# A change to a kernel

A Trainium2 kernel in Tile. Each change is traced through the code before it is run; then its result is given, and at the end why.

## The inputs

From the reference program:

~~~python
kernel_name = 'mk_decoder_preln_d4_seqx_r8_42da43'
~~~

The reference program's inputs, by name, type and shape:

~~~text
x: float32 [128, 64, 128]
ctx_1024: float32 [128, 64, 128]
mask_Bx1xSxS2_bf0: bool [128, 1, 64, 64]
L0_attn_Wq: float32 [128, 128]
L0_attn_Wk: float32 [128, 128]
L0_attn_Wv: float32 [128, 128]
L0_attn_Wo: float32 [128, 128]
L0_attn_bo: float32 [128]
L0_attn_Aq: float32 [16, 128]
L0_attn_Bq: float32 [128, 16]
L0_attn_Ak: float32 [16, 128]
L0_attn_Bk: float32 [128, 16]
L0_attn_Av: float32 [16, 128]
L0_attn_Bv: float32 [128, 16]
L0_attn_Ao: float32 [16, 128]
L0_attn_Bo: float32 [128, 16]
L0_xattn_w_q: float32 [128, 128]
L0_xattn_b_q: float32 [128]
L0_xattn_w_k: float32 [128, 128]
L0_xattn_b_k: float32 [128]
L0_xattn_w_v: float32 [128, 128]
L0_xattn_b_v: float32 [128]
L0_xattn_w_o: float32 [128, 128]
L0_xattn_b_o: float32 [128]
L0_ffn_gate_weight: float32 [64, 128]
L0_ffn_e_bias: float32 [64]
L0_ffn_w1: float32 [64, 64, 128]
L0_ffn_w2: float32 [64, 128, 64]
L0_ffn_w3: float32 [64, 64, 128]
L0_ffn_shared_gate: float32 [128, 128]
L0_ffn_shared_up: float32 [128, 128]
L0_ffn_shared_down: float32 [128, 128]
L1_attn_qkv_w: float32 [384, 128]
L1_attn_qkv_b: float32 [384]
L1_attn_proj_w: float32 [128, 128]
L1_attn_proj_b: float32 [128]
L1_attn_rel_pos_emb: float32 [255, 128]
L1_xattn_Wq: float32 [128, 128]
L1_xattn_bq: float32 [128]
L1_xattn_Wk: float32 [128, 128]
L1_xattn_bk: float32 [128]
L1_xattn_Wv: float32 [128, 128]
L1_xattn_bv: float32 [128]
L1_xattn_gamma: float32 [128]
L1_xattn_beta: float32 [128]
L1_ffn_w_gate: float32 [512, 128]
L1_ffn_w_up: float32 [512, 128]
L1_ffn_w_down: float32 [128, 512]
L2_attn_wq: float32 [128, 128]
L2_attn_wk: float32 [32, 128]
L2_attn_wv: float32 [32, 128]
L2_attn_wo: float32 [128, 128]
L2_xattn_wq: float32 [128, 128]
L2_xattn_wk: float32 [128, 128]
L2_xattn_wv: float32 [128, 128]
L2_xattn_wo: float32 [128, 128]
L2_xattn_bo: float32 [128]
L2_ffn_gate_w: float32 [16, 128]
L2_ffn_up_w: float32 [16, 512, 128]
L2_ffn_up_b: float32 [16, 512]
L2_ffn_gw: float32 [16, 512, 128]
L2_ffn_gb: float32 [16, 512]
L2_ffn_down_w: float32 [16, 128, 512]
L2_ffn_down_b: float32 [16, 128]
L2_ffn_sh_gate_w: float32 [256, 128]
L2_ffn_sh_up_w: float32 [256, 128]
L2_ffn_sh_down_w: float32 [128, 256]
L3_attn_Wq: float32 [128, 128]
L3_attn_bq: float32 [128]
L3_attn_Wk: float32 [8, 128]
L3_attn_Wv: float32 [8, 128]
L3_attn_bv: float32 [8]
L3_attn_Wo: float32 [128, 128]
L3_attn_bo: float32 [128]
L3_xattn_wq_w: float32 [128, 128]
L3_xattn_wq_b: float32 [128]
L3_xattn_wk_w: float32 [128, 128]
L3_xattn_wk_b: float32 [128]
L3_xattn_wv_w: float32 [128, 128]
L3_xattn_wv_b: float32 [128]
L3_xattn_wo_w: float32 [128, 128]
L3_xattn_wo_b: float32 [128]
L3_xattn_ln_g: float32 [128]
L3_xattn_ln_b: float32 [128]
L3_ffn_Wq: float32 [128, 128]
L3_ffn_Wk: float32 [128, 128]
L3_ffn_Wv: float32 [128, 128]
L3_ffn_Wo: float32 [128, 128]
L3_ffn_g1: float32 [128]
L3_ffn_b1: float32 [128]
L3_ffn_g2: float32 [128]
L3_ffn_b2: float32 [128]
L3_ffn_Wg: float32 [128, 8]
L3_ffn_W1: float32 [8, 128, 64]
L3_ffn_W2: float32 [8, 64, 128]
~~~

## The kernel

This version passes the check below. Parts that the changes do not touch are left out, as marked.

~~~python
from contextlib import ExitStack
import numpy as np
import concourse.bass as bass
import concourse.tile as tile
from concourse import mybir
F32 = mybir.dt.float32
BF16 = mybir.dt.bfloat16
I32 = mybir.dt.int32
U32 = mybir.dt.uint32
U8 = mybir.dt.uint8
AF = mybir.ActivationFunctionType
ALU = mybir.AluOpType
AX = mybir.AxisListType
PSUM = bass.MemoryType.PSUM
DRAM = bass.MemoryType.DRAM
P = 128
S = 64
H = 16
HD = 8
G = 4
W = G * P
# ... lines 22 to 24 left out
RSQRT8 = float(np.float32(1.0) / np.float32(np.sqrt(8.0)))
# ... lines 26 to 37 left out
ROWS = [
# ... lines 39 to 42 left out
def bc(ap, axis, n):
    v = ap.unsqueeze(axis)
    shape = list(v.shape)
    shape[axis] = n
    return v.broadcast_to(shape)
class Decoder:
    def __init__(self, ctx, tc, t, out, nt):
        self.tc, self.nc, self.t, self.out = tc, tc.nc, t, out
        self.nt, self.ng = nt, nt // G
# ... lines 52 to 55 left out
        self.dram = pool(name="dram", bufs=1, space=DRAM)
# ... lines 57 to 63 left out
        self.causal = consts[:, 256:320]
        self.causal_t = consts[:, 320:384]
        self.spread_sum = consts[:, 384:448].rearrange("p (j f) -> p j f", f=32)
        self.lower8 = consts[:, 448:512].rearrange("p (a b) -> p a b", b=8)
        self.iota = consts[:, 512:640]
# ... lines 69 to 75 left out
        with tc.tile_pool(name="consts_h", bufs=1) as hp:
# ... lines 77 to 108 left out
        self.qx = [c.tile([P, 8, W], F32, name=f"qx{i}") for i in range(2)]
# ... lines 110 to 116 left out
        with tc.tile_pool(name="rows", bufs=1) as rp:
            rows = rp.tile([len(ROWS), P], F32, name="rows")
            nc.sync.dma_start(out=rows, in_=t["rows"])
            rows3 = self.three(rows, c, "rows3")
        self.row3 = {k: rows3[:, i * P : (i + 1) * P] for i, k in enumerate(ROWS)}
        self.tables = []
    def three(self, rows, pool, name):
        nc = self.nc
        k, n = rows.shape
        with self.tc.tile_pool(name=f"{name}_t", bufs=1) as tp:
            h = tp.tile([k, 3, n], BF16, name=f"{name}_h")
            r = tp.tile([k, n], F32, name=f"{name}_r")
            nc.vector.tensor_copy(h[:, 0, :], rows)
            nc.vector.tensor_tensor(out=r, in0=rows, in1=h[:, 0, :], op=ALU.subtract)
            nc.vector.tensor_copy(h[:, 1, :], r)
            nc.vector.tensor_tensor(out=r, in0=r, in1=h[:, 1, :], op=ALU.subtract)
            nc.vector.tensor_copy(h[:, 2, :], r)
            there = self.dram.tile([3, k, n], BF16, name=f"{name}_d")
            nc.sync.dma_start(out=there.rearrange("i k n -> k i n"), in_=h)
# ... lines 136 to 143 stand in the diff
        src = self.t["x"] if src is None else src
        self.load_rows(self.x[:, g * G : (g + 1) * G, :], src, g)
    def weight(self, name, pool):
        w = pool.tile([P, P], F32, name=f"{name}_sb")
        self.nc.sync.dma_start(out=w, in_=self.t[name])
        return w
    def stats(self, src):
# ... lines 151 to 153 left out
        for i in range(G):
            nc.vector.bn_stats(st[:, i, :], src[:, i, :])
# ... lines 156 to 161 left out
    def norm_act(self, dst, src, stats):
# ... lines 163 to 168 left out
        for i in range(G):
            nc.scalar.activation(
                dst[:, i, :], src[:, i, :], AF.Identity, bias=nb[:, i : i + 1],
                scale=rs[:, i : i + 1],
            )
    def norm(self, dst, src, stats=None):
        mv, rs = self.stats(src) if stats is None else stats
        for i in range(G):
            self.nc.vector.tensor_scalar(
                out=dst[:, i, :], in0=src[:, i, :], scalar1=mv[:, i, 0:1],
                scalar2=rs[:, i : i + 1], op0=ALU.subtract, op1=ALU.mult,
            )
    def turned(self, src, pool, tag, scale=None, bias=None, name="xT"):
        nc = self.nc
        ps = self.misc.tile([P, W], F32, tag="misc", name=f"ps_{name}")
        for i in range(G):
            nc.tensor.transpose(ps[:, i * P : (i + 1) * P], src[:, i, :], self.ident)
        dst = pool.tile([P, W], F32, tag=tag, name=name)
        if scale is None and bias is None:
            nc.scalar.copy(dst, ps)
        else:
            nc.scalar.activation(
                dst, ps, AF.Identity, bias=0.0 if bias is None else bias,
# ... lines 192 to 212 stand in the diff
            ]
            at = lambda i: groups[i] if 0 <= i < ng else None
            do = lambda f, i: f(groups[i]) if 0 <= i < ng else None
            unit = lambda u: at(u // 2)
            nu = 2 * ng
            for q in groups[-self.ng :]:
# ... lines 219 to 239 stand in the diff
                linear = now and now["kind"] == "linear"
                if odd:
# ... lines 242 to 247 stand in the diff
                    if not linear:
                        do(self.measured, e + 3)
                hooked("a", u)
# ... lines 251 to 259 left out
                if odd:
                    do(self.finished, e - 1)
                    if linear:
                        do(self.normed, e + 3)
                    do(self.projected, e + 2)
                    do(self.biased, e + 2)
# ... lines 266 to 275 left out
    def place(self):
        return self.pS.tile([P, 512], F32, tag="ps", name="ps")
# ... lines 278 to 292 left out
    def normed(self, q):
        g = q["g"]
        q["xn"] = self.gp.tile([P, G, P], F32, tag="xn", name="xn", bufs=self.kept)
        norm = self.norm_act if q.get("norm") == "act" else self.norm
# ... lines 297 to 304 left out
    def biased(self, q):
        if q.get("bo") is not None:
            g = q["g"]
            xg = self.x[:, g * G : (g + 1) * G, :]
            self.nc.gpsimd.tensor_tensor(out=xg, in0=xg, in1=bc(q["bo"], 1, G), op=ALU.add)
    def turned_in(self, q):
        ps = self.place()
# ... lines 312 to 316 left out
        if q.get("affine") is not None:
            scale, bias = q["affine"]
# ... lines 319 to 323 left out
    def projected(self, q):
        nc = self.nc
        linear = q["kind"] == "linear"
        kx, qx = self.kx[q["n"] % 2], self.qx[q["n"] % 2]
        for k, src, bias, scale in (
            ("k", q["srcT"], q.get("bk"), 1.0),
            ("q", q["xT"], q.get("bq"), q["scale"] if q.get("mask") == "bias" else 1.0),
        ):
            ps = self.place()
            nc.tensor.matmul(ps, lhsT=q["w"][k], rhs=src, start=True, stop=True)
            dst = self.gp.tile([P, W], F32, tag=f"{k}T", name=f"{k}T")
            if bias is None:
                nc.scalar.activation(dst, ps, AF.Copy, scale=scale)
            else:
                nc.scalar.activation(dst, ps, AF.Identity, bias=bias, scale=scale)
            q[f"{k}T"] = dst
        q["kx"], q["qx"] = kx, qx
        if not linear:
            for h in range(4):
                nc.sync.dma_start(out=kx[h::4, h, :], in_=q["kT"][h::4, :])
# ... lines 344 to 350 stand in the diff
        ps = self.place().rearrange("p (s f) -> p s f", f=S)
        wv = q["w"]["v"].rearrange("p (i n) -> p i n", i=2)
        bv3 = q.get("bv3")
        if bv3 is not None:
            for i in range(2):
                nc.tensor.matmul(
                    ps[i * S : (i + 1) * S].rearrange("p s (j d) -> p s j d", d=8),
                    lhsT=self.ones3[:, 0:S],
                    rhs=bc(bv3.rearrange("k (j i d) -> k i j d", i=2, d=8)[:, i], 1, 2 * G),
                    start=True, stop=False,
                )
        for s in range(2 * G):
            for i in range(2):
                nc.tensor.matmul(
                    ps[i * S : (i + 1) * S, s, :],
                    lhsT=q["srcT"][:, s * S : (s + 1) * S], rhs=wv[:, i, :],
                    start=bv3 is None, stop=bv3 is None or s == 2 * G - 1,
                )
        src = ps
        if q["kind"] == "guarded":
            lo = self.gp.tile([P, 2 * G, S], F32, tag="vlo", name="vlo", bufs=1)
            nc.vector.tensor_scalar_min(lo, ps, 0.0)
            src = self.gp.tile([P, 2 * G, S], F32, tag="vg", name="vg", bufs=1)
# ... lines 374 to 376 left out
        for i in range(2):
            o = slice(i * S, (i + 1) * S)
            dst = vx[o].rearrange("p s (e j) f -> p (s e) (j f)", j=2)
            dst = dst.rearrange("p n (a d) -> p n a d", d=8)[:, :, i : i + 7 : 6, :]
# ... lines 381 to 386 left out
    def maxima(self, u, q):
# ... lines 388 to 390 left out
        mask = q.get("mask")
        t0 = (u % 2) * 2 * P
        qT, kx = q["qT"], q["kx"]
        ps = [self.place() for r in range(4)]
# ... lines 395 to 443 left out
    def weights(self, u, i, q):
        nc = self.nc
        mask, scale = q.get("mask"), q["scale"]
        t0 = (u % 2) * 2 * P + i * P
        kT, qx = q["kT"], q["qx"]
        st = self.pT.tile([P, 2, 512], F32, tag="st", name="st")
        softmax = q["kind"] != "linear"
# ... lines 451 to 494 left out
        if not softmax:
            pa, pb = [
                self.gp.tile([P, 4, P], F32, tag=f"p{k}", name=f"p{k}", bufs=3) for k in range(2)
# ... lines 498 to 509 left out
        nc.scalar.activation(p, s0, AF.Exp, scale=1.0 if mask == "bias" else scale)
# ... lines 511 to 537 left out
    def divide(self, u, q):
# ... lines 539 to 549 left out
        nc.scalar.activation(r, den, AF.Ln, bias=self.tiny if q["kind"] == "guarded" else 0.0)
        nc.scalar.activation(r, r, AF.Exp, scale=-1.0)
# ... lines 552 to 556 left out
        nc.vector.scalar_tensor_tensor(
            out=cx, in0=num, scalar=-1.0, in1=e, op0=ALU.mult, op1=ALU.mult
        )
    def finished(self, q):
        nc = self.nc
        cxT = q["cxT"]
        if "o" not in q["w"]:
            q["finish"](q, cxT)
            return
        bo3 = q.get("bo3")
        py = self.place().rearrange("p (i d) -> p i d", d=P)
        if bo3 is not None:
            nc.tensor.matmul(py, lhsT=self.ones3, rhs=bc(bo3, 1, G), start=True, stop=False)
        for i in range(G):
            nc.tensor.matmul(
                py[:, i, :], lhsT=cxT[:, i * P : (i + 1) * P], rhs=q["w"]["o"],
                start=bo3 is None, stop=bo3 is None or i == G - 1,
            )
        q["finish"](q, py)
# ... lines 576 to 594 stand in the diff
    def add_y(self, g, y):
        xg = self.x[:, g * G : (g + 1) * G, :]
# ... lines 597 to 614 stand in the diff
            nc.tensor.matmul(ps, lhsT=a[:, i, :], rhs=b[:, i, :], start=True, stop=True)
            nc.vector.scalar_tensor_tensor(
                out=w[k], in0=ps, scalar=1.0 / 16, in1=w[k], op0=ALU.mult, op1=ALU.add
# ... lines 618 to 623 stand in the diff
        )
    def l0_xattn(self, wp):
        w = self.qkvo(["L0_xattn_w_q", "L0_xattn_w_k", "L0_xattn_w_v", "L0_xattn_w_o"], wp)
        v = self.vec
        return dict(
            w=w, source="ctx", finish=self.add_to_x, bq=v["L0_xattn_b_q"], bk=v["L0_xattn_b_k"],
            bo=self.output_bias("L0_xattn_b_o", wp, w, v["L0_xattn_b_v"]),
            mask="causal", scale=RSQRT8, kind="softmax", norm="act",
        )
    def l1_attn(self, wp):
        nc = self.nc
# ... lines 635 to 661 stand in the diff
        nc.vector.tensor_copy(top, bias_t)
# ... lines 663 to 676 stand in the diff
        nc.gpsimd.tensor_tensor(out=z, in0=z, in1=bc(gamma, 1, G), op=ALU.mult)
        nc.gpsimd.tensor_tensor(out=z, in0=z, in1=bc(beta, 1, G), op=ALU.add)
        xg = self.x[:, g * G : (g + 1) * G, :]
        nc.gpsimd.tensor_tensor(out=xg, in0=xg, in1=z, op=ALU.add)
    def l1_xattn(self, wp):
        nc = self.nc
        w = self.qkvo(["L1_xattn_WqT", "L1_xattn_WkT", "L1_xattn_WvT"], wp)
        heads = self.dram.tile([self.nt * 2, H, S * HD], F32, name="l1x_heads")
        rows = heads.rearrange("s h (r d) -> (s h r) d", d=P)
        def load(q):
            g = q["g"]
            q["z"] = self.zp.tile([P, G, P], F32, tag="z", name="z")
            nc.scalar.dma_start(
                out=q["z"], in_=rows[g * W : (g + 1) * W, :].rearrange("(t p) d -> p t d", p=P)
            )
        def add(q):
            nc.gpsimd.tensor_tensor(out=q["z"], in0=q["z"], in1=q["xn"], op=ALU.add)
        def measure(q):
            q["z_stats"] = self.stats(q["z"])
        def last(q):
# ... lines 697 to 703 stand in the diff
                    cols = self.consts[:, 4 * r + d : 4 * r + d + P : 4]
                    for i in range(G):
                        nc.tensor.matmul(
# ... lines 707 to 709 left out
                nc.scalar.copy(zh[:, :, 4 * r : 4 * r + 4], ps.rearrange("h d q -> h q d"))
            for i in range(G):
                k = 2 * (g * G + i)
                nc.scalar.dma_start(
                    out=heads[k : k + 2].rearrange("s h n -> h s n"),
                    in_=zh[i * 32 : (i + 1) * 32 : 2].rearrange("h (s q) d -> h s (q d)", s=2),
                )
        return dict(
            hooks={("b", 4): load, ("a", 5): add, ("b", 5): measure, ("b", 6): last},
            w=w, source="ctx", finish=finish, bq=self.vec["L1_xattn_bq"],
            bk=self.vec["L1_xattn_bk"], bv3=self.row3["L1_xattn_bv"], kind="guarded", scale=1.0,
# ... lines 721 to 726 left out
    def l2_xattn(self, wp):
        w = self.qkvo(["L2_xattn_wqT", "L2_xattn_wkT", "L2_xattn_wvT", "L2_xattn_woT"], wp)
        return dict(
            w=w, source="ctx", finish=self.add_to_x, bo=self.output_bias("L2_xattn_bo", wp), scale=RSQRT8,
            kind="softmax",
        )
    def l3_attn(self, wp):
        w = self.qkvo(["L3_attn_WqT", "L3_attn_WkT", "L3_attn_WvT", "L3_attn_WoT"], wp)
        return dict(
            w=w, source="self", finish=self.add_to_x, bq=self.vec["L3_attn_bq"],
            bo=self.output_bias("L3_attn_bo", wp, w, self.vec["L3_attn_bv"]),
            scale=RSQRT8, kind="softmax",
        )
    def l3_xattn(self, wp):
        nc = self.nc
        w = self.qkvo(["L3_xattn_wqT", "L3_xattn_wkT", "L3_xattn_wvT", "L3_xattn_woT"], wp)
        def finish(q, y):
# ... lines 744 to 749 left out
        return dict(
            w=w, source="ctx", finish=finish, bq=self.vec["L3_xattn_wq_b"],
            bk=self.vec["L3_xattn_wk_b"], bv3=self.row3["L3_xattn_wv_b"],
            bo3=self.row3["L3_xattn_wo_b"], scale=1.0 / dk, kind="linear",
            hooks={("b", 4): last},
        )
    def l3_inner(self, wp):
        w = self.qkvo(["L3_ffn_Wq", "L3_ffn_Wk", "L3_ffn_Wv", "L3_ffn_Wo"], wp)
        def finish(q, y):
# ... lines 759 to 771 left out
        nc.vector.tensor_reduce(part, w, AX.XY, ALU.add, apply_absolute_value=True)
        ps = pp.tile([P, 1], F32, tag="qps", name="qps")
        nc.tensor.matmul(ps, lhsT=self.onesq, rhs=part, start=True, stop=True)
# ... lines 775 to 792 left out
        top = self.sm.tile([P, n], F32, name=f"top{n}")
        nc.vector.tensor_reduce(top, src, AX.X, ALU.max, apply_absolute_value=True)
# ... lines 795 to 811 left out
    def l1_ffn(self):
        nc, tc = self.nc, self.tc
        F = self.t["L1_ffn_wgT"].shape[-1]
        NC = F // P
        with ExitStack() as c:
# ... lines 817 to 821 left out
            with tc.tile_pool(name="l1f_wp", bufs=2, space=PSUM) as pp:
# ... lines 823 to 876 left out
    def l3(self):
        nc, tc = self.nc, self.tc
        E, NC = 8, 4
        v = self.vec
        self.x1 = self.dram.tile([self.ng, P, G, P], F32, name="x1")
        with tc.tile_pool(name="l3x_z", bufs=2) as zp:
            self.zp = zp
            self.chain("l3", [self.l3_attn, self.l3_xattn, self.l3_inner])
        with ExitStack() as c:
# ... lines 886 to 898 left out
            for g in range(self.ng):
                xo = sp.tile([P, G, P], F32, tag="xo", name="xo")
                nc.sync.dma_start(out=xo, in_=self.x1[g])
                xg = self.x[:, g * G : (g + 1) * G, :]
# ... lines 903 to 914 left out
                sel = self.top_of_eight(gt, 2, sp)
# ... lines 916 to 924 left out
                py = pY.tile([P, G, P], F32, tag="py", name="py")
# ... lines 926 to 950 left out
    def top_of_eight(self, v, k, pool):
# ... lines 952 to 957 left out
        nc.vector.tensor_tensor(out=eq, in0=eq, in1=bc(self.lower8, 1, n), op=ALU.mult)
# ... lines 959 to 962 left out
        nc.vector.tensor_reduce(rank, gt, AX.X, ALU.add)
        nc.vector.tensor_single_scalar(out=rank, in_=rank, scalar=float(k), op=ALU.is_lt)
        return rank
    def gather(self, dst, table, idx):
        self.nc.gpsimd.indirect_dma_start(
            out=dst, out_offset=None, in_=table,
            in_offset=bass.IndirectOffsetOnAxis(ap=idx, axis=0),
            bounds_check=table.shape[0] - 1, oob_is_err=True,
        )
    def scatter_add(self, table, src, idx):
        self.nc.gpsimd.indirect_dma_start(
            out=table, out_offset=bass.IndirectOffsetOnAxis(ap=idx, axis=0),
# ... lines 975 to 981 stand in the diff
        tables = [self.dram.tile([nt * P + P, P], F32, name=f"l0_rows_y{i}") for i in range(2)]
        turned = self.dram.tile([self.ng, P, W], F32, name="l0_turned")
        with ExitStack() as c:
            pool = lambda *a, **k: c.enter_context(tc.tile_pool(*a, **k))
            ip = pool(name="l0f_i", bufs=1)
            idx = ip.tile([P, E], I32, name="l0_idx")
            sel = ip.tile([P, nt, E], BF16, name="l0_sel")
# ... lines 989 to 997 stand in the diff
        eb = pool.tile([P, E], F32, name="eb", bufs=1)
        nc.sync.dma_start(out=eb, in_=self.t["L0_ffn_e_bias"].partition_broadcast(P))
        order = pool.tile([P, 8, 8], F32, name="order", bufs=1)
        nc.vector.tensor_scalar(
            out=order, in0=self.lower8, scalar1=1.0, scalar2=-0.5, op0=ALU.mult, op1=ALU.add
# ... lines 1003 to 1007 left out
        nc.sync.dma_start(out=rows_n[nt * P :, :], in_=z)
        for table in tables:
            nc.sync.dma_start(out=table[nt * P :, :], in_=z[:, 0:P])
        def put(q, ps):
            q["ex"] = pool.tile([P, G, E], F32, tag="ex", name="ex")
            nc.scalar.activation(
                q["ex"], ps.rearrange("p (t e) -> p t e", e=E), AF.Exp, scale=-1.0
            )
            g = q["g"]
            for table in tables:
                nc.sync.dma_start(
                    out=table[g * W : (g + 1) * W, :].rearrange("(t p) d -> p t d", p=P),
# ... lines 1020 to 1030 stand in the diff
        def biased(q):
            s, ex = q["sr"][:, :, 0:E], q["ex"]
            op(ex, ex, s, ALU.mult)
            nc.gpsimd.tensor_scalar(
                out=ex, in0=ex, scalar1=-1.0, scalar2=2.0, op0=ALU.mult, op1=ALU.add
            )
            op(s, s, ex, ALU.mult)
            q["sfc"] = pool.tile([P, G, E], F32, tag="sfc", name="sfc", bufs=3)
            op(q["sfc"], s, bc(eb, 1, G), ALU.add)
# ... lines 1040 to 1042 left out
        def pairs(q):
# ... lines 1044 to 1051 left out
        def groups(q):
            q["gs"] = pool.tile([P, G * NG], F32, tag="gs", name="gs")
            nc.vector.tensor_reduce(q["gs"], q["two"], AX.X, ALU.max)
# ... lines 1055 to 1061 stand in the diff
            nc.scalar.activation(q["cmp"], q["cmp"], AF.Sign)
        def best(q):
            cmp = q["cmp"].rearrange("p t a b -> p (t a) b")
# ... lines 1065 to 1069 left out
            op(v, v, bc(gm, 2, 8), ALU.mult)
        def choose(q):
            sfc = q["sfc"]
            rest = q["rest"] = pool.tile([P, G, E], F32, tag="rest", name="rest")
            for i in range(G):
                top = self.sm.tile([P, 8], F32, name="top8")
                nc.vector.max(out=top, in_=sfc[:, i, :])
# ... lines 1077 to 1089 stand in the diff
            )
        def total(q):
            g = q["g"]
            sm = self.sm.tile([P, G], F32, name="wsum")
            nc.vector.tensor_reduce(sm, q["rest"], AX.X, ALU.add)
            nc.vector.tensor_scalar_add(sm, sm, 1e-20)
            nc.vector.reciprocal(sm, sm)
            nc.vector.tensor_scalar_mul(q["sr"][:, :, E], sm, 2.5)
            nc.scalar.dma_start(
                out=rows_n[g * W : (g + 1) * W, P:].rearrange("(t p) e -> p t e", p=P),
# ... lines 1100 to 1109 stand in the diff
        n = E // 2
        r = cp.tile([P, n, P + 4], BF16, name="l0_r")
        for k in range(0, E, 16):
            ps = self.tile_ranks(sel, range(k, k + 16), pC, "big")
            dst = r[:, k // 2 : k // 2 + 8, 0:P]
            if k % 32 == 0:
                nc.scalar.copy(dst, ps)
            else:
                nc.vector.tensor_copy(dst, ps)
        ps = pR.tile([P, 2, 512], F32, tag="row", name="first_ps")[:, 0, 0:n]
        nc.tensor.matmul(ps, lhsT=self.tiles_before, rhs=r[:, :, P - 1], start=True, stop=True)
# ... lines 1121 to 1126 left out
        nc.vector.tensor_copy(r[:, :, P + 2 : P + 4], bc(self.tile_row, 1, n))
# ... lines 1128 to 1130 left out
        def find(e):
# ... lines 1132 to 1139 left out
            both = pR.tile([P, 2, 512], F32, tag="row", name="row")
# ... lines 1141 to 1164 left out
    def l0_experts(self, sel, idx, rows_n, tables, turned, E, F):
        nc, tc = self.nc, self.tc
        B = 8
        with ExitStack() as c:
# ... lines 1169 to 1179 left out
            with tc.tile_pool(name="l0e_pc", bufs=2, space=PSUM) as pC:
# ... lines 1181 to 1184 left out
            pS = pool(name="l0e_ps", bufs=1, space=PSUM)
# ... lines 1186 to 1190 left out
                    ps = pS.tile([P, W], F32, tag="ps", name="ps_g")
# ... lines 1192 to 1195 left out
                    ps = pS.tile([P, W], F32, tag="ps", name="ps_u")
# ... lines 1197 to 1199 left out
                    ps = pS.tile([P, G, P], F32, tag="ps", name="ps_y")
# ... lines 1201 to 1207 left out
            weights, pairs = {}, [dict() for j in range(n)]
            def load(b):
                e = b * B
                w1 = wp.tile([P, B, F], F32, tag="w1", name="w1")
                nc.sync.dma_start(out=w1, in_=self.t["L0_ffn_w1T"][:, e : e + B, :])
                w3 = wp.tile([P, B, F], F32, tag="w3", name="w3")
                nc.sync.dma_start(out=w3, in_=self.t["L0_ffn_w3T"][:, e : e + B, :])
                w2 = wp.tile([P, B // 2, P], F32, tag="w2", name="w2")
                nc.sync.dma_start(out=w2, in_=self.t["L0_ffn_w2T"][:, e // 2 : (e + B) // 2, :])
                weights[b] = w1, w3, w2
            def fetch(j):
# ... lines 1219 to 1224 left out
            def turn(j):
# ... lines 1226 to 1231 left out
            def hidden(j):
# ... lines 1233 to 1243 left out
                nc.vector.tensor_tensor(out=h, in0=ph[:, 1, :], in1=h, op=ALU.mult)
            def result(j):
                q = pairs[j]
                w2 = weights[2 * j // B][2]
                py = pY.tile([P, 2, 512], F32, tag="py", name="py")[:, :, 0:P]
                for k in range(2):
                    f = slice(k * F, (k + 1) * F)
                    nc.tensor.matmul(
                        py[:, k, :], lhsT=q["h"][f, :], rhs=w2[f, j % (B // 2), :],
                        start=True, stop=True,
                    )
                for k in range(2):
                    e, xe = 2 * j + k, q["xe"][k]
                    y = sp.tile([P, P], F32, tag=f"y{k}", name=f"y{k}")
                    nc.vector.tensor_scalar(
                        out=y, in0=py[:, k, :], scalar1=xe[:, P + e : P + e + 1],
                        scalar2=xe[:, P + E : P + E + 1], op0=ALU.mult, op1=ALU.mult,
                    )
# ... lines 1262 to 1279 stand in the diff
        nc, tc, nt = self.nc, self.tc, self.nt
        E, NSH = 16, 2
        cap = -(-nt * P // E) * 2
        nb = cap // P
        rows_n = self.dram.tile([nt * P, P + E], F32, name="l2_rows_n")
        rows_x = self.dram.tile([nt * P, P], F32, name="l2_rows_x")
        turned = self.dram.tile([self.ng, P, W], F32, name="l2_turned")
        with ExitStack() as c:
            pool = lambda *a, **k: c.enter_context(tc.tile_pool(*a, **k))
            ip = pool(name="l2f_i", bufs=1)
            idx = ip.tile([P, E, nb], I32, name="l2_idx")
            sc = ip.tile([P, nt, E], F32, name="l2_sc")
            with tc.tile_pool(name="l2f_a", bufs=2) as ap:
                def put(q, ps):
                    g = q["g"]
# ... lines 1295 to 1301 stand in the diff
                out=rows_n[:, P : P + E].rearrange("(t p) e -> p t e", p=P), in_=sc
            )
            rp = pool(name="l2f_r", bufs=1)
            rs = pool(name="l2f_s", bufs=2)
            pR = pool(name="l2f_pr", bufs=1, space=PSUM)
            with ExitStack() as c1:
                pool1 = lambda *a, **k: c1.enter_context(tc.tile_pool(*a, **k))
                find = self.l2_places(sc, idx, cap, nb, E, rp, rs, pR, pool1)
                self.l2_shared(turned, rows_x, NSH)
# ... lines 1311 to 1317 stand in the diff
        def measure(q):
            g = q["g"]
            q["stats"] = self.stats(self.x[:, g * G : (g + 1) * G, :])
        def norm(q):
            g = q["g"]
            q["fn"] = pool.tile([P, G, P], F32, tag="fn", name="fn")
            self.norm_act(q["fn"], self.x[:, g * G : (g + 1) * G, :], q["stats"])
            nc.scalar.dma_start(
                out=rows_n[g * W : (g + 1) * W, 0:P].rearrange("(t p) d -> p t d", p=P), in_=q["fn"]
            )
        def turn(q):
            ps = self.place()
            for i in range(G):
                nc.tensor.transpose(ps[:, i * P : (i + 1) * P], q["fn"][:, i, :], self.ident)
            q["fT"] = pool.tile([P, W], F32, tag="fT", name="fT")
            nc.scalar.copy(q["fT"], ps)
            nc.scalar.dma_start(out=turned[q["g"]], in_=q["fT"])
        def score(q):
            g = q["g"]
            ps = self.place()[:, 0 : G * ne]
            for i in range(G):
                nc.tensor.matmul(
                    ps[:, i * ne : (i + 1) * ne], lhsT=q["fT"][:, i * P : (i + 1) * P], rhs=wgate,
# ... lines 1341 to 1347 stand in the diff
            pool = lambda *a, **k: c.enter_context(tc.tile_pool(*a, **k))
            wp = pool(name="l2h_w", bufs=1)
            sp = pool(name="l2h_s", bufs=2)
            pH = pool(name="l2h_p", bufs=2, space=PSUM)
# ... lines 1352 to 1357 left out
            for g in range(self.ng):
                xT = sp.tile([P, W], F32, tag="xT", name="xT", bufs=3)
                nc.sync.dma_start(out=xT, in_=turned[g])
                hT = sp.tile([P, NSH, W], F32, tag="hT", name="hT")
                for k in range(NSH):
                    f = slice(k * P, (k + 1) * P)
                    ps = pH.tile([P, W], F32, tag="ph", name="ps_g")
                    nc.tensor.matmul(ps, lhsT=wsg[:, f], rhs=xT, start=True, stop=True)
                    sg = sp.tile([P, W], F32, tag="sg", name="sg")
# ... lines 1367 to 1372 left out
                py = pH.tile([P, G, P], F32, tag="py", name="py", bufs=1)
# ... lines 1374 to 1384 left out
    def l2_places(self, sc, idx, cap, nb, E, cp, sp, pR, open_pool):
# ... lines 1386 to 1391 left out
        ps = pC.tile([P, 8, P], F32, tag="big", name="ps_scT")
# ... lines 1393 to 1426 left out
        ps = count(ALU.is_gt, pack[:, 0:1])
        nc.vector.tensor_copy(pack[:, 1:2], ps)
        there = self.dram.tile([E, 2], F32, name="l2_thr")
# ... lines 1430 to 1454 left out
        before = pC.tile([P, E // 2], F32, tag="cnt", name="lvl_before")
        nc.tensor.matmul(before, lhsT=self.tiles_before, rhs=last, start=True, stop=True)
# ... lines 1457 to 1467 left out
        ps = pool.tile([P, n // 2, P], F32, tag=tag, name="tile_ranks")
# ... lines 1469 to 1478 left out
        ps = pool.tile([P, n], F32, tag=tag, name="first_ps")
        nc.tensor.matmul(ps, lhsT=self.tiles_before, rhs=last, start=True, stop=True)
# ... lines 1481 to 1502 left out
                ps = pool.tile([P, 2, 130], F32, tag=f"row{i}", name="row")
# ... lines 1504 to 1516 left out
    def l2_experts(self, idx, rows_n, rows_x, cap, nb, E, find):
        nc, tc = self.nc, self.tc
        F = self.t["L2_ffn_gwT"].shape[-1]
        NC = F // P
        HB = min(nb, 4)
        with ExitStack() as c:
# ... lines 1523 to 1534 left out
            with tc.tile_pool(name="l2e_b", bufs=1) as bp:
# ... lines 1536 to 1539 left out
            for e in range(E):
# ... lines 1541 to 1548 left out
                for b in range(0, nb, HB):
# ... lines 1550 to 1559 left out
                    for f in range(NC):
# ... lines 1561 to 1569 left out
                        nc.scalar.activation(sg, pg, AF.Silu, bias=gb[:, e, f : f + 1])
                        nc.vector.scalar_tensor_tensor(
                            out=hT[:, f, :, :], in0=pu, scalar=ub[:, e, f : f + 1], in1=sg,
                            op0=ALU.add, op1=ALU.mult,
                        )
                    py = pY.tile([P, HB, P], F32, tag="py", name="py")
                    nc.tensor.matmul(
                        py, lhsT=self.ones3, rhs=bc(db3[:, e, :], 1, HB), start=True, stop=False
# ... lines 1578 to 1582 left out
                                start=False, stop=k == HB - 1 and f == NC - 1,
                            )
                    for k in range(HB):
# ... lines 1586 to 1592 stand in the diff
    c[:, 0:128] = np.eye(P)
    c[:, 128:256] = r[:, None] < r[None, :]
    c[:, 256:320] = np.where(r[:, None] % S >= k[None, :], 0.0, NEG)
# ... lines 1596 to 1614 left out
def lay_out(inputs):
# ... lines 1616 to 1648 left out
    rel = i["L1_attn_rel_pos_emb"][64:191].reshape(127, H, HD).transpose(1, 0, 2)
# ... lines 1650 to 1705 left out
~~~

## The check

Each version is built for the chip and then run in the instruction-level simulator with its race detector on. The run must end, and the outputs must be finite and agree with the reference within bounds. A version can fail by a data race, a semaphore race, a deadlock, NaN or inf, wrong values, a read of memory that it has not written, or a refusal by the build. The simulator fills memory that was never written with NaN and refuses most reads of bytes that still belong to an earlier tile. Tile gives a tile its slot at its first write; tiles of one tag take their slots in the order in which the code first writes them, while other ready work may be reordered; a deadlock over slots is found when the kernel is built.

## Change 1, to the kernel above

~~~diff
--- before.py
+++ after.py
@@ -136,8 +136,8 @@
             out = pool.tile([3, k * n], BF16, name=name)
             nc.sync.dma_start(out=out, in_=there.rearrange("i k n -> i (k n)"))
         return out
-    def load_rows(self, dst, src, g):
-        self.nc.sync.dma_start(
+    def load_rows(self, dst, src, g, engine=None):
+        (engine or self.nc.sync).dma_start(
             out=dst, in_=src[g * W : (g + 1) * W, :].rearrange("(t p) d -> p t d", p=P)
         )
     def load_x(self, g, src=None):
@@ -192,21 +192,22 @@
                 scale=1.0 if scale is None else scale,
             )
         return dst
-    def chain(self, name, subs, hooks=None):
+    def chain(self, name, subs, hooks=None, before=None):
         nc, tc = self.nc, self.tc
         with ExitStack() as c:
             pool = lambda *a, **k: c.enter_context(tc.tile_pool(*a, **k))
+            c.enter_context(tc.manual_schedule())
+            wp = pool(name=f"{name}_w", bufs=1)
+            with tc.tile_pool(name=f"{name}_pw", bufs=2, space=PSUM) as self.pS:
+                subs = [sub(wp) for sub in subs]
+            if before is not None:
+                before()
             self.kept = 6 if name == "l1" else 5
             self.gp = pool(name=f"{name}_g", bufs=2)
             self.pS = pool(name=f"{name}_ps", bufs=4, space=PSUM)
             self.pT = pool(name=f"{name}_pt", bufs=1, space=PSUM)
             self.pO = pool(name=f"{name}_po", bufs=2, space=PSUM)
-            tc.keep_in_program_order(
-                nc.scalar.preload_act_table_set("natural_log_exp_and_others")
-            )
-            c.enter_context(tc.manual_schedule())
-            wp = pool(name=f"{name}_w", bufs=1)
-            subs = [sub(wp) for sub in subs]
+            nc.scalar.preload_act_table_set("natural_log_exp_and_others")
             ng = self.ng * len(subs)
             groups = [
                 dict(subs[i // self.ng], n=i, g=i % self.ng) for i in range(ng)
@@ -219,21 +220,24 @@
                 q["hooks"] = {**q.get("hooks", {}), **(hooks or {})}
             tables, self.tables = self.tables, []
             far = max([k[1] for q in groups for k in q.get("hooks", {})] + [5])
+            def feed(q):
+                if q["n"] < self.ng:
+                    q["fed"] = []
+                    for i, table in enumerate(tables):
+                        add = self.gp.tile([P, G, P], F32, tag=f"fed{i}", name=f"fed{i}")
+                        self.load_rows(add, table, q["g"], nc.scalar)
+                        q["fed"].append(add)
             def fed(q):
-                if q["n"] >= self.ng:
-                    return
-                g = q["g"]
-                xg = self.x[:, g * G : (g + 1) * G, :]
-                for i, table in enumerate(tables):
-                    add = self.gp.tile([P, G, P], F32, tag=f"fed{i}", name=f"fed{i}")
-                    self.load_rows(add, table, g)
-                    nc.gpsimd.tensor_tensor(out=xg, in0=xg, in1=add, op=ALU.add)
+                if q["n"] < self.ng:
+                    xg = self.x[:, q["g"] * G : (q["g"] + 1) * G, :]
+                    for add in q.pop("fed"):
+                        nc.gpsimd.tensor_tensor(out=xg, in0=xg, in1=add, op=ALU.add)
             def hooked(half, u):
                 for q in groups[max(0, (u - far) // 2) : u // 2]:
                     f = q.get("hooks", {}).get((half, u - 2 * q["n"]))
                     if f is not None:
                         f(q)
-            for u in range(-8, max(nu + 6, nu + far - 1)):
+            for u in range(-10, max(nu + 6, nu + far - 1)):
                 odd = u % 2
                 e = u // 2
                 now, then = unit(u), unit(u - 1)
@@ -242,6 +246,7 @@
                     if not linear:
                         do(self.normed, e + 3)
                 else:
+                    do(feed, e + 5)
                     do(fed, e + 4)
                     do(self.fetched, e + 3)
                     do(self.inner, e + 2)
@@ -344,7 +349,8 @@
         for r in range(4):
             for h in range(4):
                 rows = slice(r * 32 + h, (r + 1) * 32, 4)
-                nc.sync.dma_start(out=qx[rows, r % 2 * 4 + h, :], in_=q["qT"][rows, :])
+                queue = nc.scalar if q["n"] == 0 and r % 2 else nc.sync
+                queue.dma_start(out=qx[rows, r % 2 * 4 + h, :], in_=q["qT"][rows, :])
     def valued(self, q):
         nc = self.nc
         vx = q["vx"] = self.vx[q["n"] % 2]
@@ -576,19 +582,19 @@
     def output_bias(self, bo_row, wp, w=None, bv=None):
         nc = self.nc
         i = ROWS.index(bo_row)
-        row = self.t["rows"][i : i + 1, :]
-        if bv is not None:
-            ps = self.place()[0:1, 0:P]
-            nc.tensor.matmul(ps, lhsT=bv, rhs=w["o"], start=True, stop=True)
-            both = wp.tile([1, P], F32, name=f"{bo_row}_both")
-            nc.sync.dma_start(out=both, in_=row)
-            nc.vector.tensor_tensor(out=both, in0=ps, in1=both, op=ALU.add)
-            row = self.dram.tile([1, P], F32, name=f"{bo_row}_row")
-            nc.sync.dma_start(out=row, in_=both)
         bo = wp.tile([P, P], F32, name=f"{bo_row}_bo")
         nc.sync.dma_start(
-            out=bo.rearrange("p (o d) -> p o d", o=1), in_=row.partition_broadcast(P)
-        )
+            out=bo.rearrange("p (o d) -> p o d", o=1),
+            in_=self.t["rows"][i : i + 1, :].partition_broadcast(P),
+        )
+        if bv is not None:
+            many = wp.tile([P, P], F32, tag="bv_many", name="bv_many")
+            nc.vector.tensor_scalar(
+                out=many, in0=self.iota, scalar1=0.0, scalar2=bv, op0=ALU.mult, op1=ALU.add
+            )
+            ps = self.place()[:, 0:P]
+            nc.tensor.matmul(ps, lhsT=many, rhs=w["o"], start=True, stop=True)
+            nc.vector.tensor_tensor(out=bo, in0=ps, in1=bo, op=ALU.add)
         return bo
     def add_to_x(self, q, y):
         self.add_y(q["g"], y)
@@ -597,18 +603,14 @@
         self.nc.vector.tensor_tensor(out=xg, in0=y, in1=xg, op=ALU.add)
     def qkvo(self, names, pool):
         return {k: self.weight(v, pool) for k, v in zip("qkvo", names)}
-    def l1_attns(self):
-        with self.tc.tile_pool(name="l1x_z", bufs=2) as zp:
-            self.zp = zp
-            self.chain("l1", [self.l1_attn, self.l1_xattn])
     def l0_attn(self, wp):
         nc = self.nc
         for g in range(3):
             self.load_x(g)
         w = self.qkvo(["L0_attn_WqT", "L0_attn_WkT", "L0_attn_WvT", "L0_attn_WoT"], wp)
-        a = wp.tile([16, 4, P], F32, name="lora_a")
+        lora = wp.tile([16, 8, P], F32, tag="small", name="lora")
+        a, b = lora[:, 0:4, :], lora[:, 4:8, :]
         nc.sync.dma_start(out=a, in_=self.t["lora_A"])
-        b = wp.tile([16, 4, P], F32, name="lora_b")
         nc.sync.dma_start(out=b, in_=self.t["lora_BT"])
         for i, k in enumerate("qkvo"):
             ps = self.place()[:, 0:P]
@@ -618,6 +620,17 @@
             )
         for g in range(3, self.ng):
             self.load_x(g)
+        self.rel = {}
+        for k in ("rel", "rel_r"):
+            rel = wp.tile([H, 8, P], F32, tag="small", name=f"{k}_sb")
+            rel = rel.rearrange("h a (b d) -> h (a b) d", d=HD)[:, 0:127, :]
+            nc.sync.dma_start(out=rel, in_=self.t[k])
+            tab = wp.tile([H, 127], F32, name=f"{k}_tab")
+            nc.vector.tensor_reduce(tab, rel, AX.X, ALU.add)
+            self.rel[k] = self.dram.tile([H, S * 127], F32, name=f"{k}_scratch")
+            nc.gpsimd.dma_start(
+                out=self.rel[k].rearrange("h (t u) -> h t u", u=127), in_=bc(tab, 1, S)
+            )
         return dict(
             w=w, source="self", finish=self.add_to_x, bo=self.output_bias("L0_attn_bo", wp), scale=RSQRT8,
             kind="softmax",
@@ -635,27 +648,31 @@
         w = self.qkvo(["L1_attn_WqT", "L1_attn_WkT", "L1_attn_WvT", "L1_attn_projT"], wp)
         v = self.vec
         self.biasm = wp.tile([P, H, S], F32, name="biasm")
-        there = lambda name: self.zp.tile([P, P, HD], F32, tag="zh", name=name)
-        for k, causal in (("rel", self.causal), ("rel_r", self.causal_t)):
-            rel = there(f"{k}_sb")[0:H, 0:127, :]
-            nc.sync.dma_start(out=rel, in_=self.t[k])
-            dst = self.biasm
-            if k == "rel_r":
-                dst = bias_t = there("bias_t").rearrange("p (a b) d -> p a (b d)", b=8)
-            tab = wp.tile([H, 127], F32, name=f"{k}_tab")
-            nc.vector.tensor_reduce(tab, rel, AX.X, ALU.add)
-            scratch = self.dram.tile([H, S * 127], F32, name=f"{k}_scratch")
-            nc.sync.dma_start(
-                out=scratch.rearrange("h (t u) -> h t u", u=127), in_=bc(tab, 1, S)
-            )
+        both = wp.tile([P, H, S], BF16, name="bias_hm")
+        low = wp.tile([P, H, S], BF16, name="bias_l")
+        self.bias_t = both, low
+        with self.tc.tile_pool(name="l1_bias", bufs=1) as bp:
+            self.l1_biases(bp)
+        bqs = wp.tile([P, 1], F32, name="bqs")
+        nc.vector.tensor_scalar_mul(bqs, v["L1_attn_bq"], RSQRT8)
+        return dict(
+            w=w, source="self", finish=self.add_to_x, bq=bqs, bk=v["L1_attn_bk"],
+            bo=self.output_bias("L1_attn_proj_b", wp, w, v["L1_attn_bv"]),
+            mask="bias", scale=RSQRT8, kind="softmax",
+        )
+    def l1_biases(self, pool):
+        nc = self.nc
+        both, low = self.bias_t
+        bias_t = pool.tile([P, H, S], F32, name="bias_t")
+        for k, dst, causal in (
+            ("rel", self.biasm, self.causal), ("rel_r", bias_t, self.causal_t)
+        ):
+            scratch = self.rel[k]
             view = scratch[:, 63 : 63 + S * 126].rearrange("h (t v) -> t h v", v=126)[:, :, 0:S]
             for s in range(2):
                 nc.sync.dma_start(out=dst[s * S : (s + 1) * S], in_=view)
             nc.vector.tensor_tensor(out=dst, in0=dst, in1=bc(causal, 1, H), op=ALU.add)
-        both = wp.tile([P, H, S], BF16, name="bias_hm")
-        low = wp.tile([P, H, S], BF16, name="bias_l")
-        top = self.zp.tile([P, G, P], F32, tag="z", name="bias_h").bitcast(BF16)
-        top = top.rearrange("p g d -> p (g d)").rearrange("p (h k) -> p h k", k=S)
+        top = pool.tile([P, H, S], BF16, name="bias_h")
         nc.vector.tensor_copy(top, bias_t)
         nc.vector.tensor_copy(both[0:S], top[0:S])
         nc.vector.tensor_tensor(out=bias_t, in0=bias_t, in1=top, op=ALU.subtract)
@@ -663,14 +680,6 @@
         nc.vector.tensor_copy(both[S:P], top[S:P])
         nc.vector.tensor_tensor(out=bias_t, in0=bias_t, in1=top, op=ALU.subtract)
         nc.vector.tensor_copy(low, bias_t)
-        self.bias_t = both, low
-        bqs = wp.tile([P, 1], F32, name="bqs")
-        nc.vector.tensor_scalar_mul(bqs, v["L1_attn_bq"], RSQRT8)
-        return dict(
-            w=w, source="self", finish=self.add_to_x, bq=bqs, bk=v["L1_attn_bk"],
-            bo=self.output_bias("L1_attn_proj_b", wp, w, v["L1_attn_bv"]),
-            mask="bias", scale=RSQRT8, kind="softmax",
-        )
     def normed_add(self, q, gamma, beta):
         nc, g, z = self.nc, q["g"], q["z"]
         self.norm(z, z, q["z_stats"])
@@ -697,7 +706,7 @@
             self.normed_add(q, self.spread["L1_xattn_gamma"], self.spread["L1_xattn_beta"])
         def finish(q, cxT):
             g = q["g"]
-            zh = self.zp.tile([P, P, HD], F32, tag="zh", name="zh")
+            zh = self.zh[q["n"] % 2]
             for r in range(2):
                 ps = self.place().rearrange("p (d q) -> p d q", d=4)
                 for d in range(4):
@@ -975,7 +984,7 @@
             in_=src, in_offset=None, bounds_check=table.shape[0] - 1, oob_is_err=True,
             compute_op=ALU.add,
         )
-    def l0(self):
+    def l0_l1(self):
         nc, tc, nt = self.nc, self.tc, self.nt
         E, F = 64, 64
         rows_n = self.dram.tile([nt * P + P, P + E + 1], F32, name="l0_rows_n")
@@ -989,9 +998,14 @@
             with tc.tile_pool(name="l0f_a", bufs=2) as ap:
                 hooks = self.l0_ahead(E, sel, rows_n, tables, turned, ap)
                 self.chain("l0", [self.l0_attn, self.l0_xattn], hooks)
-            c.enter_context(tc.manual_schedule())
-            self.l0_experts(sel, idx, rows_n, tables, turned, E, F)
-        self.tables = tables
+            def before():
+                self.l0_experts(sel, idx, rows_n, tables, turned, E, F)
+                self.tables = tables
+            self.zp = pool(name="l1x_z", bufs=2)
+            zh = sel.rearrange("p t e -> p (t e)").bitcast(F32)
+            self.zh = [zh[:, i * W * 2 : (i + 1) * W * 2] for i in range(2)]
+            self.zh = [z.rearrange("p (q d) -> p q d", d=HD) for z in self.zh]
+            self.chain("l1", [self.l1_attn, self.l1_xattn], before=before)
     def l0_ahead(self, E, sel, rows_n, tables, turned, pool):
         nc, nt = self.nc, self.nt
         NG = 8
@@ -1020,11 +1034,10 @@
                     in_=bc(z[:, 0:P], 1, G),
                 )
         op = lambda o, a, b, f: nc.gpsimd.tensor_tensor(out=o, in0=a, in1=b, op=f)
-        def above_one(q):
-            nc.gpsimd.tensor_scalar(
+        def sigmoid(q):
+            nc.vector.tensor_scalar(
                 out=q["ex"], in0=q["ex"], scalar1=1.0, scalar2=1e37, op0=ALU.add, op1=ALU.min
             )
-        def sigmoid(q):
             sr = q["sr"] = pool.tile([P, G, E + 1], F32, tag="sr", name="sr", bufs=4)
             nc.scalar.activation(sr[:, :, 0:E], q["ex"], AF.Ln)
             nc.scalar.activation(sr[:, :, 0:E], sr[:, :, 0:E], AF.Exp, scale=-1.0)
@@ -1055,7 +1068,6 @@
             v = q["gs"].rearrange("p (t n) -> p t n", n=NG)
             q["cmp"] = pool.tile([P, G, 8, 8], F32, tag="cmp", name="cmp")
             op(q["cmp"], bc(v, 2, 8), bc(v, 3, 8), ALU.subtract)
-        def compared(q):
             nc.scalar.activation(q["cmp"], q["cmp"], AF.Sign)
         def ordered(q):
             op(q["cmp"], q["cmp"], bc(order, 1, G), ALU.add)
@@ -1077,13 +1089,11 @@
                 nc.vector.match_replace(
                     out=rest[:, i, :], in_to_replace=top, in_values=sfc[:, i, :], imm_value=-1e30
                 )
-        def mark(q):
+        def chosen(q):
             g = q["g"]
             nc.scalar.activation(
                 sel[:, g * G : (g + 1) * G, :], q["rest"], AF.Relu, bias=minus, scale=-2e-30
             )
-        def chosen(q):
-            g = q["g"]
             nc.gpsimd.tensor_tensor(
                 out=q["rest"], in0=q["sr"][:, :, 0:E], in1=sel[:, g * G : (g + 1) * G, :],
                 op=ALU.mult,
@@ -1100,10 +1110,10 @@
                 in_=q["sr"],
             )
         return {
-            **self.ahead("L0_ffn_gateT", E, put, rows_n, turned, pool, 5),
-            ("b", 9): above_one, ("a", 10): sigmoid, ("b", 10): biased, ("b", 11): pairs,
-            ("b", 12): groups, ("a", 13): compared, ("b", 13): ordered, ("b", 14): best,
-            ("b", 15): choose, ("a", 16): mark, ("b", 16): chosen, ("b", 17): total,
+            **self.ahead("L0_ffn_gateT", E, put, rows_n, turned, pool),
+            ("b", 6): sigmoid, ("a", 7): biased, ("b", 7): pairs, ("a", 8): groups,
+            ("b", 8): ordered, ("a", 9): best, ("b", 9): choose, ("a", 10): chosen,
+            ("b", 10): total,
         }
     def l0_places(self, sel, idx, E, cp, sp, pC, pR):
         nc = self.nc
@@ -1262,18 +1272,17 @@
                     self.scatter_add(tables[k], y, idx[:, e : e + 1])
             do = lambda f, j: f(j) if 0 <= j < n else None
             steps = shared()
-            done = 0
             for j in range(-5, n + 2):
+                do(fetch, j + 3)
+                do(result, j - 1)
+                next(steps, None)
                 do(find, j + 5)
-                do(fetch, j + 3)
                 do(turn, j + 1)
+                if j % 2:
+                    next(steps, None)
                 do(hidden, j)
-                while done < (j + 5) * (3 * self.ng + 1) // (n - 2):
-                    next(steps, None)
-                    done += 1
-                do(result, j - 1)
-                if j % (B // 2) == 0:
-                    do(lambda j: load(j // (B // 2)), j + B // 2)
+                if j % (B // 2) == 1:
+                    do(lambda j: load(j // (B // 2)), j + B // 2 - 1)
             for _ in steps:
                 pass
     def l2(self):
@@ -1295,7 +1304,7 @@
                     nc.scalar.copy(
                         sc[:, g * G : (g + 1) * G, :], ps.rearrange("p (t e) -> p t e", e=E)
                     )
-                hooks = self.ahead("L2_ffn_gateT", E, put, rows_n, turned, ap, 4)
+                hooks = self.ahead("L2_ffn_gateT", E, put, rows_n, turned, ap)
                 self.chain("l2", [self.l2_attn, self.l2_xattn], hooks)
             nc.scalar.activation(sc, sc, AF.Sigmoid)
             nc.sync.dma_start(
@@ -1311,7 +1320,7 @@
             self.l2_experts(idx, rows_n, rows_x, cap, nb, E, find)
         for g in range(self.ng):
             self.load_x(g, rows_x)
-    def ahead(self, gate, ne, put, rows_n, turned, pool, at):
+    def ahead(self, gate, ne, put, rows_n, turned, pool):
         nc = self.nc
         wgate = pool.tile([P, ne], F32, name="wgate", bufs=1)
         nc.sync.dma_start(out=wgate, in_=self.t[gate])
@@ -1341,7 +1350,7 @@
                     start=True, stop=True,
                 )
             put(q, ps)
-        return {("b", at): measure, ("b", at + 1): norm, ("b", at + 2): turn, ("b", at + 3): score}
+        return {("b", 4): measure, ("a", 5): norm, ("b", 5): turn, ("a", 6): score}
     def l2_shared(self, turned, rows_x, NSH):
         nc, tc = self.nc, self.tc
         with ExitStack() as c:
@@ -1586,7 +1595,7 @@
                         y = sp.tile([P, P], F32, tag=f"y{k}", name=f"y{k}")
                         nc.vector.tensor_scalar_mul(y, py[:, k, :], xe[k][:, P + e : P + e + 1])
                         self.scatter_add(rows_x, y, idx[:, e, b + k : b + k + 1])
-ORDER = ["l0", "l1_attns", "l1_ffn", "l2", "l3"]
+ORDER = ["l0_l1", "l1_ffn", "l2", "l3"]
 def constants():
     c = np.zeros((P, 972), np.float32)
     r, k = np.arange(P), np.arange(S)
~~~

### Trace

1. Inventory, in diff order.
- `load_rows` gains an `engine` argument.
- `chain`: `manual_schedule`, `wp` and the sub-layer setup move ahead of the `gp`/`pS`/`pT`/`pO` pools. Setup uses a two-bank PSUM pool `_pw`. `before()` then runs, and the activation-table preload becomes a plain call.
- `fed` splits into `feed` (DMA on the scalar queue) and `fed` (add). The loop starts at u = -10.
- The qx DMAs alternate queues for n = 0.
- `output_bias`: the DRAM round trip becomes a matmul with a [P,P] `bv_many`.
- `l1_attns` goes away.
- `l0_attn`: lora and both rel loads share tag `small`, and the scratches are written here by a gpsimd DMA.
- `l1_attn` builds its biases in pool `l1_bias`.
- `zh` becomes two views of `sel`.
- `l0_l1` runs the experts as `before`.
- Hooks are merged and compressed to offsets 4 to 10.
- The expert loop is reordered.
- `ahead` has fixed slots, and ORDER changes.

2. Chain pools. `with tc.tile_pool(name=f"{name}_pw", bufs=2, space=PSUM) as self.pS` gives `place()` two banks during setup. It closes before `before()` opens the expert PSUM pools and before `pS` (4) + `pT` (2) + `pO` (2) = 8 banks. Each setup tile is consumed directly: lora by `scalar_tensor_tensor`, the bias by `tensor_tensor`. Two slots suffice.

3. Can `wp` receive tiles after a nested pool has closed, as `bqs` does after `l1_bias`? `__init__` already opens `consts_h`, closes it, and then calls `c.tile([P, 8, W]...)` on the outer pool. That form is in the passing code, and the pools still close in stack order.

4. Tables. `chain` reads `tables, self.tables = self.tables, []` after `before()`, and `before` sets `self.tables = tables`. So l1 sees both tables. For the other chains the list is empty, `q["fed"] = []`, and the pop succeeds.

5. Feed by hand. `do(feed, e + 5)`: u = -10 gives e = -5, feed(0). u = -8 gives feed(1), then `do(fed, e + 4)` = fed(0). u = -6 gives feed(2), fed(1). feed(2) needs the slot of feed(0), whose only reader fed(0) was issued at u = -8. `gp` has bufs=2 and two are live at most. Group 15 is fed at u = 20 and added at u = 22. Fetch comes at 2n-6, after the add at 2n-8, as before. At u = -10 `unit` gives None. `hooked` slices `groups[0:-5]`, but the offset u-2n is negative, so no key matches.

6. The scalar DMA in `feed` reads tables that gpsimd scatters wrote. DMA completion is not ordered by queue; the tables are DRAM tiles, so the dependency is tracked and carries a semaphore wait. All the scatters are traced earlier, so no cycle arises.

7. Output bias. `many = iota*0 + bv` is [P,128], since iota is `consts[:, 512:640]`. The matmul out[m,n] = sum_k bv[k]·Wo[k,n] gives the same row on all partitions. `ps[:, 0:P]` lies in one bank. The add has one PSUM input plus SBUF `bo`, which is legal for VectorE. An immediate and a pointer scalar mix legally. If iota held NaN, zero times it would be NaN; the iota fill is not printed, but it is a loaded constant named for an index ramp. The value matches the old one up to rounding.

8. Tag `small`, one slot. lora is [16,8,128], 4 KiB. Both halves are written before the matmuls that read them. `rel` is first written after those matmuls in program order, and `rel_r` after the `tensor_reduce` of `rel`. Each wait is on earlier instructions. The view: 8·(16·8) gives 128 rows of 8, cut to 127. DMA and reduction cover the same 127, so no unwritten byte is read. H = 16 partitions fits.

9. Scratch. `bc(tab, 1, S)` is [16,64,127] into a row of 64·127 = 8128. The view reads 63 to 63+8064 = 8127, in bounds. l1 reads it as `self.rel[k]`, set during the l0 chain, which runs first. The gpsimd DMA is a plain copy, F32 to F32, with 1024 short rows.

10. Bias split. `top` is now its own BF16 [P,16,64], written before each read. `both` and `low` are written inside `l1_biases`, and `self.bias_t` is set before the call. Arithmetic order is unchanged.

11. `zh` over `sel`: does it fit? Each view takes W·2 = 1024 F32 = 4 KiB, so 8 KiB in all. `sel` holds nt·64·2 bytes. `tile_ranks` stacks two experts' tiles on 128 partitions, so nt = 64 and sel is 8192 bytes: an exact fit. The view (q d) with d=8 is [P,128,8], as before.

12. Lifetime of `sel`. Its last readers are in `l0_experts`, traced in `before()`. The first `zh` write is in an l1_xattn `finish`, far later. Pool `l0f_i` stays open until `c` closes, after the l1 chain. n and n+2 share a view; the DMA reads of one and the scalar writes of the next touch the same tile, so the access history orders them.

13. Hooks. Order: measure b4, norm a5, turn b5, score/put a6, sigmoid b6, biased a7, pairs b7, groups a8, ordered b8, best a9, choose b9, chosen a10, total b10. Every producer precedes its consumer. `finished(n)` falls at u = 2n+3, before b4. The last group ends at u = nu-2+10, and the range end `nu + far - 1` includes it.

14. Slots. `sr` lives b6 to b10, and n+2's sigmoid comes at u = 2n+10 after `total(n)`, because groups ascend; three live at most, four slots. `sfc` lives a7 to b9: two live, three slots. `ex` lives a6 to a7, `rest` b9 to b10, `cmp` a8 to a9: two slots hold.

15. `score` now takes a `place()` in an "a" hook. It is consumed by `put` at once. The lines between maxima's four places and their readers are left out; nothing printed keeps a place across functions.

16. `sigmoid` moves the add/min to VectorE on SBUF F32, which is legal, with the same numbers. The merged Sign follows the subtract and the merged multiply follows Relu; each pair is tracked across engines.

17. Expert loop, n = 32. j=-5: find(0). j=-3: fetch(0), find(2), load block 0, since -3 % 4 is 1 and the argument is 0. j=-1: turn(0). j=0: hidden(0). j=1: result(0), load block 1. j=4: hidden(4) uses block 1. j=5: load block 2, while block 0's last reader result(3) ran at j=4. j=25: block 7; j=29: argument 32, skipped. Fetch trails find by two pairs. Could `find` finish an older pair with a lag? `do` stops it at 31, so a lagged find would never finish the last pairs.

18. Pair slots. fetch(j+3) still precedes result(j-1), so `xe` needs the same five. result before hidden shortens `h`. Steps: 39 + 20 = 59 calls against about 49, then a drain loop; `next(steps, None)` is safe after the end.

19. Space. During the experts, l1's `wp` (about 13 KiB) and `z` (4 KiB) are now also open. The expert total cannot be formed from the printed lines. In the l1 chain sel's 8 KiB replaces zh's 8 KiB. The l0 chain grows by about 1 KiB.

20. qx queues: for n = 0 only, disjoint rows on SP and ACT, both HWDGE and each with its own tracked wait.

21. Weighing. No printed line gives a failure. The riskiest new access is `zh` over `sel`, closed by the exact 8192 bytes and by `self.chain("l1", ..., before=before)` running the experts first. What remains is SBUF space during the experts and the unprinted lines. The forecast is a pass.

Verdict before the run: it passes the check (chance of passing: 80 in 100).

### Result

The version passed the check. It also gave the right result on a Trainium2 chip.

## Why change 1 passed

A near version was refused by the build:

~~~text
ValueError: Not enough space for pool "l0_g" with 49 kb per partition, max_allocated=0 in MemoryType.SB. There was 42.28125 kb per partition left
  Pool allocated at kernel.py:198
  line 1704, in kernel: with tile.TileContext(nc) as tc, ExitStack() as ctx:
~~~

From that version to this one (the hunks that bear on the fault; 6 others are left out):

~~~diff
--- before.py
+++ after.py
@@ -611,7 +609,7 @@
             self.load_x(g)
         w = self.qkvo(["L0_attn_WqT", "L0_attn_WkT", "L0_attn_WvT", "L0_attn_WoT"], wp)
-        a = wp.tile([16, 4, P], F32, name="lora_a")
+        lora = wp.tile([16, 8, P], F32, tag="small", name="lora")
+        a, b = lora[:, 0:4, :], lora[:, 4:8, :]
         nc.sync.dma_start(out=a, in_=self.t["lora_A"])
-        b = wp.tile([16, 4, P], F32, name="lora_b")
         nc.sync.dma_start(out=b, in_=self.t["lora_BT"])
         for i, k in enumerate("qkvo"):
@@ -625,5 +623,6 @@
         self.rel = {}
         for k in ("rel", "rel_r"):
-            rel = wp.tile([H, 127, HD], F32, name=f"{k}_sb")
+            rel = wp.tile([H, 8, P], F32, tag="small", name=f"{k}_sb")
+            rel = rel.rearrange("h a (b d) -> h (a b) d", d=HD)[:, 0:127, :]
             nc.sync.dma_start(out=rel, in_=self.t[k])
             tab = wp.tile([H, 127], F32, name=f"{k}_tab")
~~~

The tightest place is SBUF while the l0 chain opens its work pool. `chain` now opens `wp` and runs the sub-layer builders before `self.gp = pool(name=f"{name}_g", bufs=2)`, and `l0_attn` has taken over the `rel` and `rel_r` loads.

The near version gave each its own `wp` tile: `lora_a` and `lora_b` at 2048 bytes a partition, and two `[H, 127, HD]` tiles at 4064. That is 12224 bytes. A tile on 16 partitions still reserves its bytes on all 128; the message's per-partition count fits it. The build refused `l0_g`: 49 KB wanted, 42.28125 left, so 6880 bytes short.

This version puts all of them in `tag="small"` with `bufs=1`, `[16, 8, P]` and `[H, 8, P]`, one slot of 4096 bytes. It saves 8128 bytes, enough by 1248 if nothing else in that phase differs. The rule, that the open pools must fit together, comes from the message.

Sharing is safe because the uses are consecutive. The LoRA matmuls precede the `rel` load, and `tensor_reduce` into `tab` precedes the `rel_r` load. Tile orders each reuse.

The trace in hindsight. The forecast was right. Step 8 came nearest: it showed that the single `small` slot is reused safely, but not that the build needs it. Step 19 put l0 growth at about 1 KiB; recounted, two tabs of 508 bytes (512 reserved each) plus `bv_many` less the old `both` row give 1024. It never set this against the space there, of which by the message only about 1248 bytes remain once that growth is in, and placed the remaining doubt in the experts' phase. The pass settles that doubt and the fit of `zh` in `sel`. Steps 11 (nt = 64), 15 and 18 leaned on left-out lines, as did the iota fill in step 7.

To carry over. When setup loads move into a weight pool that stays open under a large work pool, add up the short-lived tiles in bytes per partition, even those on 16 partitions, and check that tiles sharing one slot are used strictly one after another.
